# A change to a kernel

A Trainium2 kernel in Tile for eight cores. Each change is traced through the code before it is run; then its result is given, and at the end why.

## The inputs

From the reference program:

~~~python
kernel_name = 'mk_prb_d1_jaxref_r8_1e1753'
~~~

The reference program's inputs, by name, type and shape, before any split over the cores:

~~~text
L0_attn_X: bfloat16 [2, 2048, 128]
L0_attn_Wq: bfloat16 [4, 128, 128]
L0_attn_Wk: bfloat16 [4, 128, 128]
L0_attn_Wv: bfloat16 [4, 128, 128]
L0_attn_Wg: bfloat16 [4, 128, 128]
L0_attn_Wo: bfloat16 [4, 128, 128]
L0_attn_W1: bfloat16 [4, 128, 256]
L0_attn_W2: bfloat16 [4, 256, 128]
L0_attn_ln_scale: bfloat16 [128]
L0_attn_ln_bias: bfloat16 [128]
L0_attn_gn_scale: bfloat16 [4, 128]
L0_attn_gn_bias: bfloat16 [4, 128]
L0_ffn_wg: bfloat16 [128, 8]
L0_ffn_W1: bfloat16 [8, 128, 512]
L0_ffn_b1: bfloat16 [8, 512]
L0_ffn_W2: bfloat16 [8, 512, 128]
L0_ffn_b2: bfloat16 [8, 128]
~~~

## The kernel

This version passes the check below.

~~~python
from contextlib import nullcontext
import numpy as np
import ml_dtypes
from concourse import mybir
import concourse.bass as bass
F32 = mybir.dt.float32
F16 = mybir.dt.float16
I32 = mybir.dt.int32
BF = mybir.dt.bfloat16
ALU = mybir.AluOpType
ACT = mybir.ActivationFunctionType
AX = mybir.AxisListType
L, D, F, H, DH = 4, 128, 256, 8, 16
E, FE = 8, 512
EPS = 1e-5
CAP = int(4096 / 8 * 1.25) + 1
SLOTS = 128
NB, U = 4, 2
NU = NB // U
MAGIC = float(0x5F3759DF)
def input_shard_spec():
    return {"L0_attn_X": ("core_a", ("core_b", "hbm"), None)}
def _tables():
    f32 = np.float32
    gam = (1.0 - np.exp(np.linspace(np.log(1 / 32), np.log(1 / 64), H, dtype=f32))).astype(np.float64)
    t = np.arange(512, dtype=np.float64)
    gq = np.exp((t[:, None] - 256) * np.log(gam)[None, :])
    gk = np.exp(-(t[:, None] - 256) * np.log(gam)[None, :])
    inv = (1.0 / 10000.0 ** (np.arange(0, DH, 2, dtype=f32) / DH)).astype(f32)
    rot = np.zeros((8, 128, 2, 2, NB, 128), f32)
    for c in range(8):
        pos = (np.arange(512) + 512 * (c % 4)).astype(f32)
        ang = (pos[:, None] * inv[None, :]).astype(f32)
        cs, sn = np.cos(ang), np.sin(ang)
        cc = np.repeat(cs, 2, axis=1)
        sg = np.stack([-sn, sn], axis=-1).reshape(512, DH)
        for i, (g, s) in enumerate(((gq, 1.0), (gk, -1.0))):
            tc_ = (g[:, :, None] * cc[:, None, :]).reshape(NB, 128, D)
            ts_ = (g[:, :, None] * s * sg[:, None, :]).reshape(NB, 128, D)
            rot[c, :, i, 0] = tc_.transpose(1, 0, 2)
            rot[c, :, i, 1] = ts_.transpose(1, 0, 2)
    cb = np.zeros((128, 5, 128), f32)
    cb[:, 0] = np.eye(128)
    cb[:, 1] = np.triu(np.ones((128, 128)))
    hh = np.arange(128) // DH
    cb[:, 2] = hh[:, None] == hh[None, :]
    cb[:, 3] = 1.0
    pp, qq = np.arange(128), np.arange(32)
    for i in range(4):
        cb[:, 4, 32 * i:32 * i + 32] = pp[:, None] == 4 * qq[None, :] + i
    cf = np.zeros((8, 128, 80), f32)
    for c in range(8):
        for r in range(8):
            if r // 4 == c // 4 and r < c:
                cf[c, :, r] = (gam ** (512.0 * (c - r)))[hh]
            if r < c:
                cf[c, :, 8 + r] = 1.0
        cf[c, :, 16] = (hh % 2) == 0
        cf[c, :, 17] = (hh % 2) == 1
        cf[c, :, 18:26] = 8 - np.arange(8)
        cf[c, :, 26:34] = np.arange(128)[:, None] + 128 * np.arange(8)[None, :]
        cf[c, :, 34:42] = 128 * np.arange(8)
        cf[c, :, 48:80] = (hh % 2)[:, None] == (np.arange(32) // DH)[None, :]
    dwt = np.zeros((8, 128, 8, 128), f32)
    for c in range(8):
        for r in range(8):
            dwt[c, :, r] = np.diag(cf[c, :, r])
    sel = np.zeros((8, 8, 128), f32)
    for e in range(8):
        sel[e, e] = 1.0
    bf = ml_dtypes.bfloat16
    return rot.astype(bf), cb.astype(bf), cf, sel.astype(bf), dwt.astype(bf)
def kernel(tc, ins, outs):
    nc = tc.nc
    out = outs[0]
    rot_np, cb_np, cf_np, sel_np, dw_np = _tables()
    rot_d = nc.inline_tensor(rot_np, name="rot_tab")
    cb_d = nc.inline_tensor(cb_np, name="cb_tab")
    cf_d = nc.inline_tensor(cf_np, name="cf_tab")
    sel_d = nc.inline_tensor(sel_np, name="sel_tab")
    dw_d = nc.inline_tensor(dw_np, name="dw_tab")
    I = {k[3:]: v for k, v in ins.items()}
    V, A, P, T, S = nc.vector, nc.scalar, nc.gpsimd, nc.tensor, nc.sync
    grp = [list(range(8))]
    with tc.sbuf_pool(name="const", bufs=1) as cp, tc.sbuf_pool(name="work", bufs=2) as wp, \
            tc.psum_pool(name="px", bufs=1) as px, tc.psum_pool(name="pw", bufs=4) as pw:
        def bank(dt=F32):
            return pw.tile([128, 512 if dt == F32 else 1024], dt, tag="w", name="w")
        def mm(o, lhsT, rhs, start, stop=True):
            return T.matmul(o, lhsT=lhsT, rhs=rhs, start=start, stop=stop, skip_group_check=True)
        x = cp.tile([128, NB, D], BF, name="x")
        S.dma_start(out=x[:], in_=I["attn_X"][0].rearrange("(j p) d -> p j d", p=128))
        cb = cp.tile([128, 5, 128], BF, name="cb")
        vecb = cp.tile([128, 2 + 2 * L], BF, name="vecb")
        wqkv = cp.tile([128, L, 384], BF, name="wqkv")
        wg = cp.tile([128, L, D], BF, name="wg")
        wo = cp.tile([128, L, D], BF, name="wo")
        w1 = cp.tile([128, L, F], BF, name="w1")
        w2 = cp.tile([128, L, 2, D], BF, name="w2")
        rot = cp.tile([128, 2, 2, NB, 128], BF, name="rot")
        cf = cp.tile([128, 80], F32, name="cf")
        wgm = cp.tile([128, E], BF, name="wgm")
        sel = cp.tile([8, E, 128], BF, name="sel")
        b1r = cp.tile([E, FE], BF, name="b1r")
        b2r = cp.tile([E, D], BF, name="b2r")
        w1m = cp.tile([128, E, FE], BF, name="w1m")
        w2m = cp.tile([128, E, 4, D], BF, name="w2m")
        pid = S.partition_id()
        def ld(eng, dst, src):
            eng.dma_start(out=dst, in_=src)
        def ld_l(eng, dst, name, ls):
            eng.dma_start(out=dst, in_=I["attn_" + name][ls].rearrange("l d f -> d l f"))
        dw = cp.tile([128, 8, 128], BF, name="dw")
        l0, l1 = slice(0, 1), slice(1, L)
        ld(A, cb[:], cb_d[:, :, :])
        for i in range(2):
            ld(A, vecb[:, i:i + 1], I["attn_ln_" + ("scale", "bias")[i]][:].rearrange("(p o) -> p o", o=1))
        ld_l(A, wqkv[:, l0, 128:256], "Wk", l0)
        ld_l(S, wqkv[:, l0, 256:384], "Wv", l0)
        ld_l(S, wqkv[:, l0, 0:128], "Wq", l0)
        for i in (1, 0):
            ld(S, rot[:, i], rot_d[bass.ds(pid, 1), :, i].rearrange("o p s j f -> p (o s) j f"))
        ld(S, cf[:], cf_d[bass.ds(pid, 1), :, :].rearrange("o p f -> p (o f)"))
        ld_l(S, wg[:, l0], "Wg", l0)
        ld_l(S, wo[:, l0], "Wo", l0)
        for i in range(2):
            ld(S, vecb[:, 2 + i * L:2 + L + i * L], I["attn_gn_" + ("scale", "bias")[i]][:, :].rearrange("l p -> p l"))
        ld(S, dw[:], dw_d[bass.ds(pid, 1)].rearrange("o p r f -> p (o r) f"))
        ld_l(S, w1[:, l0], "W1", l0)
        ld(S, w2[:, l0], I["attn_W2"][l0].rearrange("l (c p) d -> p l c d", c=2))
        ld(S, wgm[:], I["ffn_wg"][:, :])
        for i, n in ((2, "Wv"), (1, "Wk"), (0, "Wq")):
            ld_l(S, wqkv[:, l1, 128 * i:128 * i + 128], n, l1)
        ld_l(S, wg[:, l1], "Wg", l1)
        ld_l(S, wo[:, l1], "Wo", l1)
        def late_loads(after):
            with tc.issue_after(after.ins):
                ld_l(A, w1[:, l1], "W1", l1)
                ld(A, w2[:, l1], I["attn_W2"][l1].rearrange("l (c p) d -> p l c d", c=2))
                ld(A, sel[:], sel_d[:, :, :])
                ld(A, b1r[:], I["ffn_b1"][:, :])
                ld(A, b2r[:], I["ffn_b2"][:, :])
                for g in range(2):
                    es = slice(4 * g, 4 * g + 4)
                    ld(A, w1m[:, es], I["ffn_W1"][es].rearrange("e d f -> d e f"))
                for g in range(2):
                    es = slice(4 * g, 4 * g + 4)
                    ld(A, w2m[:, es], I["ffn_W2"][es].rearrange("e (c p) d -> p e c d", c=4))
        ident, tri, bdm, ones, perm = (cb[:, i] for i in range(5))
        wtab, prior, par, keyc, pcol, e128 = (cf[:, a:b] for a, b in ((0, 8), (8, 16), (16, 18), (18, 26), (26, 34), (34, 42)))
        par32 = cf[:, 48:80]
        nhalf = cp.tile([128, NB], F32, name="nhalf")
        V.memset(nhalf[:], -0.5)
        zz = cp.tile([128, 256], BF, name="zz")
        V.memset(zz[:], 0.0)
        warm = cp.tile([128, 1], F32, name="warm")
        A.activation(warm[:], nhalf[:, 0:1], ACT.Gelu_apprx_tanh)
        st = cp.tile([128, NB, 6], F32, name="st0")
        mv = cp.tile([128, NB, 2], F32, name="mv0")
        for j in range(NB):
            V.bn_stats(st[:, j], x[:, j])
        for j in range(NB):
            V.bn_aggr(mv[:, j], st[:, j])
        ve = cp.tile([128, NB], F32, name="ve0")
        r0 = cp.tile([128, NB], F32, name="r0")
        v01 = cp.tile([128, NB], F32, name="v01")
        r01 = cp.tile([128, NB], F32, name="r01")
        V.tensor_scalar(v01[:], mv[:, :, 1], 1.0 + EPS, EPS * EPS, ALU.mult, ALU.add)
        for u in range(NU):
            js = slice(U * u, U * u + U)
            P.tensor_tensor(r01[:, js], v01[:, js], nhalf[:, js], ALU.pow)
        V.tensor_scalar(ve[:], mv[:, :, 1], EPS, None, ALU.add)
        pow0 = P.tensor_tensor(r0[:], ve[:], nhalf[:], ALU.pow)
        xh0 = cp.tile([128, NB, D], BF, name="xh0")
        for j in range(NB):
            xh_last = V.tensor_scalar(xh0[:, j], x[:, j], mv[:, j, 0:1], r01[:, j:j + 1], ALU.subtract, ALU.mult)
        vec = cp.tile([128, 2 + 2 * L], F32, name="vec")
        lns, lnb = vec[:, 0:1], vec[:, 1:2]
        V.tensor_copy(vec[:, 0:2], vecb[:, 0:2])
        iota_i = cp.tile([128, E * SLOTS], I32, name="iota_i")
        iota = cp.tile([128, E * SLOTS], F16, name="iota")
        wv = wqkv[:, :, 256:384].rearrange("p l (h v) -> p l h v", h=H)
        vm = cp.tile([128, L, H], F32, name="vm")
        wos = cp.tile([128, L, 2, D], BF, name="wos")
        wsum = cp.tile([128, L, 2], F32, name="wsum")
        wrow = cp.tile([128, L, 4], BF, name="wrow")
        w2s = cp.tile([128, L, 2], F32, name="w2s")
        wot = cp.tile([128, L, 2, D], F32, name="wot")
        def prep_v(l):
            V.tensor_reduce(vm[:, l], wv[:, l], axis=AX.X, op=ALU.add)
            V.tensor_scalar(vm[:, l], vm[:, l], 1.0 / DH, None, ALU.mult)
            V.tensor_tensor(wv[:, l], wv[:, l], vm[:, l].unsqueeze(2).to_broadcast([128, H, DH]), ALU.subtract)
        def prep_o(l):
            for k in range(2):
                V.tensor_scalar(wot[:, l, k], wo[:, l], vec[:, 2 + k * L + l:3 + k * L + l], 0.0, ALU.mult, ALU.add, accum_out=wsum[:, l, k:k + 1])
            V.tensor_scalar(wsum[:, l], wsum[:, l], 1.0 / D, None, ALU.mult)
            V.tensor_tensor(wos[:, l], wot[:, l], wsum[:, l].unsqueeze(2).to_broadcast([128, 2, D]), ALU.subtract)
            V.tensor_copy(wrow[:, l, 0:2], wsum[:, l])
            if l < L - 1:
                V.tensor_reduce(w2s[:, l], w2[:, l], axis=AX.X, op=ALU.add)
                V.tensor_scalar(w2s[:, l], w2s[:, l], 1.0 / D, None, ALU.mult)
                V.tensor_tensor(w2[:, l], w2[:, l], w2s[:, l].unsqueeze(2).to_broadcast([128, 2, D]), ALU.subtract)
                V.tensor_copy(wrow[:, l, 2:4], w2s[:, l])
        xres = [px.tile([128, U, D], F32, name=f"xres{u}") for u in range(NU)]
        bb = [px.tile([128, 512], F32, name=f"bb{u}") for u in range(NU)]
        for u in range(NU):
            mm(xres[u][:].rearrange("p j d -> p (j d)"), zz[:, 0:128], zz[:], True)
        xn = cp.tile([128, NB, D], BF, name="xn")
        def residual_init():
            for j in range(NB):
                V.tensor_scalar(xres[j // U][:, j % U], x[:, j], mv[:, j, 0:1], r0[:, j:j + 1], ALU.subtract, ALU.mult)
                A.activation(xn[:, j], xres[j // U][:, j % U], ACT.Copy)
        keep = {}
        def rms(u):
            X = xres[u]
            ss = wp.tile([128, 3], F32, name="ss", bufs=4)
            s6 = wp.tile([128, 6], F32, name="s6", bufs=4)
            sj = wp.tile([128, D], BF, name="sj")
            A.activation(sj[:], X[:, 1], ACT.Square, scale=float(D) ** -0.5, accum_out=ss[:, 2:3])
            V.bn_stats(s6[:], X[:, 0])
            V.bn_aggr(ss[:, 0:2], s6[:])
            v1 = wp.tile([128, U], F32, name="v1", bufs=4)
            V.tensor_scalar(v1[:], ss[:, 1:3], EPS, None, ALU.add)
            rr = wp.tile([128, U], F32, name="rr", bufs=4)
            P.tensor_tensor(rr[:], v1[:], nhalf[:, 0:U], ALU.pow)
            xh = wp.tile([128, U, D], BF, name="xh", bufs=3)
            V.tensor_tensor(xh[:], X[:], rr[:].unsqueeze(2).to_broadcast([128, U, D]), ALU.mult)
            return xh
        def transposed(xh, tp):
            tb = tp.bitcast(BF)
            for i in range(U):
                T.transpose(tb[:, 128 * i:128 * i + 128], xh[:, i], ident)
            xT_ = wp.tile([128, U * 128], BF, name="lnT", bufs=4)
            A.activation(xT_[:], tb[:, 0:U * 128], ACT.Identity, bias=lnb, scale=lns)
            return xT_
        def stage_a1(l, u):
            js = slice(U * u, U * u + U)
            W = U * 128
            xh = xh0[:, js] if l == 0 else rms(u)
            tq = bank()
            lnT = transposed(xh, tq[:, 256:384])
            kv = bb[u][:].rearrange("p (j f) -> p j f", j=U)
            qkv = wp.tile([128, U, 384], BF, name="qkv", bufs=4)
            for i in range(U):
                mm(kv[:, i], lnT[:, 128 * i:128 * i + 128], wqkv[:, l, 128:384], True)
            A.activation(qkv[:, :, 128:256], kv[:, :, 0:128], ACT.Copy)
            A.activation(qkv[:, :, 256:384], kv[:, :, 128:256], ACT.Copy)
            for i in range(U):
                mm(tq[:, 128 * i:128 * i + 128], lnT[:, 128 * i:128 * i + 128], wqkv[:, l, 0:128], True)
            A.activation(qkv[:, :, 0:128], tq[:, 0:W].rearrange("p (j f) -> p j f", j=U), ACT.Copy)
            rq = []
            for i, eng in ((1, V), (0, P)):
                ra = wp.tile([128, U, 128], BF, name=f"ra{i}", bufs=3)
                rb = wp.tile([128, U, 128], BF, name=f"rb{i}", bufs=3)
                src = qkv[:, :, 128 * i:128 * i + 128]
                eng.tensor_tensor(ra[:], src, rot[:, i, 0, js], ALU.mult)
                eng.tensor_tensor(rb[:].rearrange("p j (a s) -> p (j a) s", s=2), src.rearrange("p j (a s) -> p j a s", s=2)[:, :, :, ::-1],
                                  rot[:, i, 1, js].rearrange("p j (a s) -> p (j a) s", s=2), ALU.mult)
                rq.append((ra, rb))
            keep[l, u] = dict(lnT=lnT, qkv=qkv, rk=rq[0], rq=rq[1])
        def state_end(l):
            sp = bank()
            keep[l, "sp"] = sp
            for g in range(4):
                rows = slice(32 * g, 32 * g + 32)
                for i in range(NB):
                    kk = keep[l, i // U]
                    for a in range(2):
                        mm(sp[rows, 384:416], kk["rk"][a][:, i % U, rows], kk["qkv"][:, i % U, 256 + 32 * g:288 + 32 * g], i == 0 and a == 0, i == NB - 1 and a == 1)
            se_ = wp.tile([128, 32], BF, name="se_")
            V.tensor_tensor(se_[:], sp[:, 384:416], par32, ALU.mult)
            keep[l, "se"] = se_
        def state_prefix(l):
            sp = keep[l, "sp"]
            sm = wp.tile([128, NB - 1, 128], BF, name="sm", bufs=2)
            for b in range(NB - 1):
                for i in range(b + 1):
                    kk = keep[l, i // U]
                    for a in range(2):
                        mm(sp[:, 128 * b:128 * b + 128], kk["rk"][a][:, i % U], kk["qkv"][:, i % U, 256:384], i == 0 and a == 0, i == b and a == 1)
            V.tensor_tensor(sm[:], sp[:, 0:384].rearrange("p (b f) -> p b f", b=NB - 1), bdm.unsqueeze(1).to_broadcast([128, NB - 1, 128]), ALU.mult)
            keep[l, "sm"] = sm
        def exchange(l):
            ev = cp.tile([128, 8, 32], BF, name=f"ev{l}")
            se_ = keep[l, "se"]
            with tc.collective(replica_groups=grp, shared_outs=[ev[:]], sems=1) as cc:
                (recv,) = cc.sems
                inc = cc.remote_dma_broadcast_einops(ev[:], se_[:], remote_sem=recv, repeat="R p f -> S p R f")
                cc.wait_inc(recv, inc, acquire=[ev[:]])
            keep[l, "ev"] = ev
        def stage_a2(l, u):
            k = keep[l, u]
            W = U * 128
            qtp = bank()
            for c, r in ((W, k["rk"]), (0, k["rq"])):
                for i in range(U):
                    for a in range(2):
                        mm(qtp[:, c + 128 * i:c + 128 * i + 128], r[a][:, i], ident, a == 0, a == 1)
            qT = wp.tile([128, W], BF, name="qT", bufs=3)
            kT = wp.tile([128, 2, W], BF, name="kT", bufs=3)
            A.activation(kT[:, 0], qtp[:, W:2 * W], ACT.Copy, scale=par[:, 0:1])
            V.tensor_scalar(kT[:, 1], qtp[:, W:2 * W], par[:, 1:2], None, ALU.mult)
            A.activation(qT[:], qtp[:, 0:W], ACT.Copy)
            k["qT"] = qT
            ams = []
            for g in range(4):
                at = bank()
                rows = slice(32 * g, 32 * g + 32)
                for i in range(U):
                    for e in range(2):
                        c = 256 * i + 128 * e
                        mm(at[:, c:c + 128], kT[rows, e, 128 * i:128 * i + 128], qT[rows, 128 * i:128 * i + 128], True)
                am = wp.tile([128, 2 * U, 128], BF, name=f"am{g}", bufs=2)
                if g % 2 == 0:
                    V.tensor_tensor(am[:], at[:].rearrange("p (a n) -> p a n", n=128), tri.unsqueeze(1).to_broadcast([128, 2 * U, 128]), ALU.mult)
                else:
                    ar = wp.tile([128, 2 * U, 128], BF, name=f"ar{g}", bufs=2)
                    keep["a0"] = A.activation(ar[:], at[:].rearrange("p (a n) -> p a n", n=128), ACT.Copy)
                    P.affine_select(am[:], ar[:], pattern=[[0, 2 * U], [1, 128]], compare_op=ALU.is_ge, fill=0.0, base=0, channel_multiplier=-1)
                ams.append(am)
            gp = bank()
            mm(gp[:, 0:W], wg[:, l], k["lnT"][:], True)
            th = wp.tile([128, W], BF, name="th")
            A.activation(th[:], gp[:, 0:W], ACT.Tanh, scale=0.5)
            gT = wp.tile([128, W], BF, name="gT", bufs=4)
            V.scalar_tensor_tensor(gT[:], th[:], 1.0, gp[:, 0:W], ALU.add, ALU.mult)
            k["gT"] = gT
            y = bb[u]
            sm = keep[l, "sm"]
            first = True
            for i in range(U):
                j = U * u + i
                if j > 0:
                    mm(y[:, 128 * i:128 * i + 128], qT[:, 128 * i:128 * i + 128], sm[:, j - 1], first, False)
                    first = False
                for h in range(H):
                    mm(y[:, 128 * i + 16 * h:128 * i + 16 * h + 16], ams[h // 2][:, 2 * i + h % 2], k["qkv"][:, i, 256 + 16 * h:272 + 16 * h], first, False)
                    first = False
        def cross_state(l):
            ev = keep[l, "ev"]
            s0p = bank()
            for r in range(8):
                mm(s0p[:, 0:32], dw[:, r], ev[:, r], r == 0, r == 7)
            s0 = wp.tile([128, 128], BF, name="s0")
            V.tensor_tensor(s0[:].rearrange("p (g f) -> p g f", g=4), s0p[:, 0:32].unsqueeze(1).to_broadcast([128, 4, 32]), bdm.rearrange("p (g f) -> p g f", g=4), ALU.mult)
            keep[l, "s0"] = s0
        def stage_b(l, u, after):
            k = keep[l, u]
            y, qT, gT, s0 = bb[u], k["qT"], k["gT"], keep[l, "s0"]
            W = U * 128
            X = xres[u]
            for i in range(U):
                sl = slice(128 * i, 128 * i + 128)
                mm(y[:, sl], qT[:, sl], s0[:], False)
            sq = wp.tile([128, W], F32, name="sq")
            A.activation(sq[:], y[:, 0:W], ACT.Square)
            G = U * H
            gv = wp.tile([128, G], F32, name="gv")
            gr = V.tensor_reduce(gv[:], sq[:].rearrange("p (a v) -> p a v", v=DH), axis=AX.X, op=ALU.add)
            keep.setdefault("gv0", gr)
            V.tensor_scalar(gv[:], gv[:], 1.0 / DH, EPS, ALU.mult, ALU.add)
            gy = wp.tile([128, G], F32, name="gy")
            gt = wp.tile([128, G], F32, name="gt")
            V.tensor_scalar(gy[:].bitcast(I32), gv[:].bitcast(I32), -0.5, MAGIC, ALU.mult, ALU.add)
            for _ in range(2):
                V.tensor_tensor(gt[:], gy[:], gy[:], ALU.mult)
                V.scalar_tensor_tensor(gt[:], gt[:], -0.5, gv[:], ALU.mult, ALU.mult)
                V.scalar_tensor_tensor(gy[:], gt[:], 1.5, gy[:], ALU.add, ALU.mult)
            yn = wp.tile([128, W], BF, name="yn")
            V.tensor_tensor(yn[:].rearrange("p (a v) -> p a v", v=DH), y[:, 0:W].rearrange("p (a v) -> p a v", v=DH), gy[:].unsqueeze(2).to_broadcast([128, G, DH]), ALU.mult)
            ytp = y[:, 256:384].bitcast(BF)
            for i in range(U):
                T.transpose(ytp[:, 128 * i:128 * i + 128], yn[:, 128 * i:128 * i + 128], ident)
            yg = wp.tile([128, W], BF, name="yg")
            V.tensor_tensor(yg[:], ytp[:, 0:W], gT[:], ALU.mult)
            for i in range(U):
                sl = slice(128 * i, 128 * i + 128)
                mm(X[:, i], gT[:, sl], wos[:, l, 1], False, False)
                mm(X[:, i], yg[:, sl], wos[:, l, 0], False)
            if l == L - 1:
                for i in range(U):
                    sl = slice(128 * i, 128 * i + 128)
                    mm(y[:, i:i + 1], gT[:, sl], wrow[:, l, 1:2], i == 0, False)
                    mm(y[:, i:i + 1], yg[:, sl], wrow[:, l, 0:1], False)
                V.tensor_tensor(mean[u][:], mean[u][:], y[:, 0:U], ALU.add)
                js = slice(U * u, U * u + U)
                V.tensor_tensor(base[:, js], base[:, js], mean[u][:].unsqueeze(2).to_broadcast([128, U, D]), ALU.add)
            lnT = transposed(rms(u), y[:, 384:512])
            for c in range(2):
                mm(y[:, W * c:W * c + W], w1[:, l, 128 * c:128 * c + 128], lnT[:], True)
            hT = wp.tile([128, 2, W], BF, name="hT", bufs=3)
            with tc.issue_after(after.ins) if after else nullcontext():
                h_inst = A.activation(hT[:].rearrange("p c w -> p (c w)"), y[:, 0:2 * W], ACT.Gelu_apprx_tanh)
            for i in range(U):
                for c in range(2):
                    mm(X[:, i], hT[:, c, 128 * i:128 * i + 128], w2[:, l, c], False, c == 1)
            for i in range(U if l < L - 1 else 0):
                sl = slice(128 * i, 128 * i + 128)
                mm(y[:, i:i + 1], gT[:, sl], wrow[:, l, 1:2], i == 0, False)
                mm(y[:, i:i + 1], yg[:, sl], wrow[:, l, 0:1], False, False)
                for c in range(2):
                    mm(y[:, i:i + 1], hT[:, c, sl], wrow[:, l, 2 + c:3 + c], False, c == 1)
            mts = mean[u]
            if l == 0:
                V.tensor_copy(mts[:], y[:, 0:U])
            elif l < L - 1:
                V.tensor_tensor(mts[:], mts[:], y[:, 0:U], ALU.add)
            return h_inst
        base = cp.tile([128, NB, D], F32, name="base")
        mean = [cp.tile([128, U], F32, name=f"mean{u}") for u in range(NU)]
        def layer(l, after=None):
            for u in range(NU):
                stage_a1(l, u)
            state_end(l)
            exchange(l)
            state_prefix(l)
            for u in range(NU):
                stage_a2(l, u)
            if l == 0:
                late_loads(keep["a0"])
            cross_state(l)
            if l == 0:
                with tc.issue_after(xh_last.ins):
                    V.tensor_scalar(vec[:, 2:], vecb[:, 2:], 0.5, None, ALU.mult)
                    residual_init()
                    prep_o(0)
            hi_ = [stage_b(l, u, after) for u in range(NU)]
            if l == 0:
                with tc.issue_after(keep["gv0"].ins), tc.high_priority(offset=-2000):
                    for k in range(1, L):
                        prep_v(k)
                        prep_o(k)
            return hi_[-1]
        prep_v(0)
        layer(0)
        h1 = layer(1)
        with tc.high_priority(offset=-4000):
            xT_p = bank(BF)
            for j in range(NB):
                T.transpose(xT_p[:, 128 * j:128 * j + 128], x[:, j], ident)
            xT = cp.tile([128, 512], BF, name="xT")
            A.activation(xT[:], xT_p[:, 0:512], ACT.Copy)
            lg = bank()
            for j in range(NB):
                mm(lg[:, 8 * j:8 * j + 8], xT[:, 128 * j:128 * j + 128], wgm[:], j == 0)
            mm(lg[:, 32:40], ones, wgm[:], False)
            cs = cp.tile([128, E], F32, name="cs")
            V.tensor_copy(cs[:], lg[:, 32:40])
            lgs = cp.tile([128, NB, E], F32, name="lgs")
            V.tensor_tensor(lgs[:], cs[:].unsqueeze(1).to_broadcast([128, NB, E]), mv[:, :, 0:1].to_broadcast([128, NB, E]), ALU.mult)
            V.tensor_tensor(lgs[:], lg[:, 0:32].rearrange("p (j e) -> p j e", j=NB), lgs[:], ALU.subtract)
            V.tensor_tensor(lgs[:], lgs[:], r0[:].unsqueeze(2).to_broadcast([128, NB, E]), ALU.mult)
            mx = cp.tile([128, NB], F32, name="mx")
            V.tensor_reduce(mx[:], lgs[:], axis=AX.X, op=ALU.max)
            V.tensor_tensor(lgs[:], lgs[:], mx[:].unsqueeze(2).to_broadcast([128, NB, E]), ALU.subtract)
            tz = cp.tile([128, NB, E], F32, name="tz")
            A.activation(tz[:], lgs[:], ACT.Tanh, scale=0.5)
            den = cp.tile([128, NB, E], F32, name="den")
            V.tensor_scalar(den[:], tz[:], -1.0, 1.0, ALU.mult, ALU.add)
            V.reciprocal(den[:], den[:])
            V.scalar_tensor_tensor(tz[:], tz[:], 1.0, den[:], ALU.add, ALU.mult)
            sm_ = cp.tile([128, NB], F32, name="sm_")
            V.tensor_reduce(sm_[:], tz[:], axis=AX.X, op=ALU.add)
            cw = cp.tile([128, NB], F32, name="cw")
            V.reciprocal(cw[:], sm_[:])
            key = cp.tile([128, NB, E], F32, name="key")
            V.tensor_scalar(key[:], lgs[:], 0.0, None, ALU.is_ge)
            V.tensor_tensor(key[:], key[:], keyc.unsqueeze(1).to_broadcast([128, NB, E]), ALU.mult)
            V.tensor_reduce(mx[:], key[:], axis=AX.X, op=ALU.max)
            oh = cp.tile([128, NB, E], BF, name="oh")
            V.tensor_tensor(oh[:], key[:], mx[:].unsqueeze(2).to_broadcast([128, NB, E]), ALU.is_equal)
            cum = bank()
            for j in range(NB):
                mm(cum[:, 8 * j:8 * j + 8], tri, oh[:, j], j == 0, j == 0)
                for i in range(j):
                    mm(cum[:, 8 * j:8 * j + 8], ones, oh[:, i], False, i == j - 1)
            for i in range(NB):
                mm(cum[:, 32:40], ones, oh[:, i], False, i == 3)
            cnt = cp.tile([128, E], F32, name="cnt")
            V.tensor_copy(cnt[:], cum[:, 32:40])
            cums = cp.tile([128, NB, E], F32, name="cums")
            V.tensor_tensor(cums[:], cum[:, 0:32].rearrange("p (j e) -> p j e", j=NB), oh[:], ALU.mult)
            cnts = cp.tile([128, 8, E], F32, name="cnts")
            with tc.collective(replica_groups=grp, shared_outs=[cnts[:]], sems=1) as cc:
                (recv,) = cc.sems
                inc = cc.remote_dma_broadcast_einops(cnts[:], cnt[:], remote_sem=recv, repeat="R p f -> S p R f")
                cc.wait_inc(recv, inc, acquire=[cnts[:]])
            rk = cp.tile([128, NB], F32, name="rk")
            V.tensor_reduce(rk[:], cums[:], axis=AX.X, op=ALU.add)
            ok = cp.tile([128, NB], F32, name="ok")
            V.tensor_scalar(ok[:], rk[:], float(SLOTS), None, ALU.is_le)
            V.tensor_scalar(rk[:], rk[:], 1.0, None, ALU.subtract)
            se = cp.tile([128, NB, E], F32, name="se")
            V.tensor_tensor(se[:], oh[:], e128.unsqueeze(1).to_broadcast([128, NB, E]), ALU.mult)
            sb = cp.tile([128, NB], F32, name="sb")
            V.tensor_reduce(sb[:], se[:], axis=AX.X, op=ALU.add)
            slot = cp.tile([128, NB], F32, name="slot")
            V.tensor_tensor(slot[:], rk[:], sb[:], ALU.add)
            V.scalar_tensor_tensor(slot[:], slot[:], 1.0, ok[:], ALU.add, ALU.mult)
            V.tensor_scalar(slot[:], slot[:], -1.0, None, ALU.add)
            lo = cp.tile([128, NB], BF, name="lo")
            hi = cp.tile([128, NB], BF, name="hi")
            V.tensor_tensor(hi[:], sb[:], ok[:], ALU.mult)
            V.tensor_tensor(lo[:], slot[:], hi[:], ALU.subtract)
            ovm = cp.tile([128, 1], F32, name="ovm")
            V.tensor_reduce(ovm[:], cnt[:], axis=AX.X, op=ALU.max)
            ovi = cp.tile([128, 1], I32, name="ovi")
            V.tensor_copy(ovi[:], ovm[:])
            off = cp.tile([128, E], F32, name="off")
            V.tensor_tensor(cnts[:], cnts[:], prior.unsqueeze(2).to_broadcast([128, 8, E]), ALU.mult)
            V.tensor_reduce(off[:], cnts[:].rearrange("p r e -> p e r"), axis=AX.X, op=ALU.add)
            V.tensor_tensor(se[:], oh[:], off[:].unsqueeze(1).to_broadcast([128, NB, E]), ALU.mult)
            gate = cp.tile([128, NB], F32, name="gate")
            V.tensor_reduce(gate[:], se[:], axis=AX.X, op=ALU.add)
            V.tensor_tensor(gate[:], gate[:], rk[:], ALU.add)
            V.scalar_tensor_tensor(gate[:], gate[:], float(CAP), cw[:], ALU.is_lt, ALU.mult)
            P.iota(iota_i[:], pattern=[[1, E * SLOTS]], base=0, channel_multiplier=0)
            P.tensor_copy(iota[:], iota_i[:])
            pm = cp.tile([128, NB, E * SLOTS], BF, name="pm")
            for j in range(NB):
                V.tensor_scalar(pm[:, j], iota[:], slot[:, j:j + 1], None, ALU.is_equal)
            xg = cp.tile([128, E * SLOTS], BF, name="xg")
            for g in range(2):
                xp = bank()
                for j in range(NB):
                    mm(xp[:], xn[:, j], pm[:, j, 512 * g:512 * g + 512], j == 0, j == 3)
                A.activation(xg[:, 512 * g:512 * g + 512], xp[:], ACT.Copy)
            srp = bank()
            for j in range(NB):
                sl = slice(128 * j, 128 * j + 128)
                mm(srp[:, sl], hi[:, j:j + 1].to_broadcast([128, 128]), ident, j == 0, False)
                mm(srp[:, sl], lo[:, j:j + 1].to_broadcast([128, 128]), ident, False)
            srow = cp.tile([128, 512], F16, name="srow")
            A.activation(srow[:], srp[:], ACT.Copy)
            pt = cp.tile([128, E, 512], BF, name="pt")
            for e in range(E):
                V.tensor_scalar(pt[:, e], srow[:], pcol[:, e:e + 1], None, ALU.is_equal)
            ys = cp.tile([128, E, D], BF, name="ys")
            hss = []
            with tc.issue_after(h1.ins):
                for e in range(E):
                    hp = bank()
                    for c in range(4):
                        sl = slice(128 * c, 128 * c + 128)
                        mm(hp[:, sl], b1r[:, sl], sel[:, e], c == 0, False)
                        mm(hp[:, sl], w1m[:, e, sl], xg[:, 128 * e:128 * e + 128], False)
                    hs = wp.tile([128, 4, 128], BF, name="hsg", bufs=8)
                    gm = A.activation(hs[:].rearrange("p c s -> p (c s)"), hp[:], ACT.Gelu)
                    hss.append(hs)
            for q in range(4):
                yp = bank()
                for e in (2 * q, 2 * q + 1):
                    yq = yp[:, 128 * (e % 2):128 * (e % 2) + 128]
                    mm(yq, sel[:, e], b2r[:], e % 2 == 0, False)
                    for c in range(4):
                        mm(yq, hss[e][:, c], w2m[:, e, c], False, c == 3)
                A.activation(ys[:, 2 * q:2 * q + 2].rearrange("p e d -> p (e d)"), yp[:, 0:256], ACT.Copy)
                mo = bank()
            for j in range(NB):
                for e in range(E):
                    mm(mo[:, 128 * j:128 * j + 128], pt[:, e, 128 * j:128 * j + 128], ys[:, e], j == 0 and e == 0, e == 7)
            for j in range(NB):
                V.scalar_tensor_tensor(base[:, j], mo[:, 128 * j:128 * j + 128], gate[:, j:j + 1], x[:, j], ALU.mult, ALU.add)
        layer(2, gm)
        ovr = nc.values_load(ovi[0:1, 0:1], min_val=0, max_val=512)
        with tc.If(ovr > SLOTS):
            xnT_p = bank(BF)
            ohT_p = bank(BF)
            ohv = wp.tile([128, NB, E], BF, name="ohv", bufs=1)
            nok = wp.tile([128, NB], F32, name="nok", bufs=1)
            V.tensor_scalar(nok[:], ok[:], -1.0, 1.0, ALU.mult, ALU.add)
            V.tensor_tensor(ohv[:], oh[:], nok[:].unsqueeze(2).to_broadcast([128, NB, E]), ALU.mult)
            for j in range(NB):
                T.transpose(xnT_p[:, 128 * j:128 * j + 128], xn[:, j], ident)
                T.transpose(ohT_p[0:8, 128 * j:128 * j + 128], ohv[:, j], ident)
            xnT = wp.tile([128, 512], BF, name="xnT", bufs=1)
            V.tensor_copy(xnT[:], xnT_p[:, 0:512])
            ohT = wp.tile([8, 512], BF, name="ohT", bufs=1)
            V.tensor_copy(ohT[:], ohT_p[0:8, 0:512])
            mo = bank()
            for e in range(E):
                mk = bank()
                mm(mk[:], sel[:, e], ohT[:], True)
                xm = wp.tile([128, 512], BF, name="xm", bufs=1)
                V.tensor_tensor(xm[:], xnT[:], mk[:], ALU.mult)
                b1e = wp.tile([8, FE], BF, name="b1e", bufs=1)
                V.tensor_scalar(b1e[:], b1r[:], sel[:, e, 0:1], None, ALU.mult)
                for c in range(4):
                    hp = bank()
                    mm(hp[:], b1e[:, 128 * c:128 * c + 128], ohT[:], True, False)
                    mm(hp[:], w1m[:, e, 128 * c:128 * c + 128], xm[:], False)
                    hs = wp.tile([128, 512], BF, name="hs", bufs=2)
                    A.activation(hs[:], hp[:], ACT.Gelu)
                    mm(mo[:], w2m[:, e, c], hs[:], e == 0 and c == 0, False)
            mm(mo[:], b2r[:], ohT[:], False)
            mos = wp.tile([128, 512], BF, name="mos", bufs=1)
            V.tensor_copy(mos[:], mo[:])
            for j in range(NB):
                T.transpose(xnT_p[:, 128 * j:128 * j + 128], mos[:, 128 * j:128 * j + 128], ident)
            for j in range(NB):
                V.scalar_tensor_tensor(base[:, j], xnT_p[:, 128 * j:128 * j + 128], gate[:, j:j + 1], base[:, j], ALU.mult, ALU.add)
        layer(L - 1)
        allf = cp.tile([128, 8, 512], BF, name="allf")
        fo = cp.tile([128, 512], BF, name="fo")
        ov = out[:, :, :].flatten().rearrange("(r p f) -> p r f", r=8, p=128)
        for u in range(NU):
            fin = cp.tile([128, U, D], BF, name=f"fin{u}")
            V.tensor_tensor(fin[:], xres[u][:], base[:, U * u:U * u + U], ALU.add)
            pb = bank()
            for i in range(U):
                rows = slice(32 * (U * u + i), 32 * (U * u + i) + 32)
                for q in range(4):
                    mm(pb[rows, 128 * q:128 * q + 128], perm[:, 32 * q:32 * q + 32], fin[:, i], True)
            ps = slice(64 * u, 64 * u + 64)
            A.activation(fo[ps, 0:256], pb[ps, 0:256], ACT.Copy)
            V.tensor_copy(fo[ps, 256:512], pb[ps, 256:512])
        with tc.collective(replica_groups=grp, shared_outs=[allf[:]], sems=1) as cc:
            (recv,) = cc.sems
            inc = cc.remote_dma_broadcast_einops(allf[:], fo[:], remote_sem=recv, repeat="R p f -> S p R f")
            cc.wait_inc(recv, inc, acquire=[allf[:]])
        S.dma_start(out=ov[:, 0:4], in_=allf[:, 0:4])
        A.dma_start(out=ov[:, 4:8], in_=allf[:, 4:8])
~~~

## The check

Each version is built for the chip and then run in the instruction-level simulator with its race detector on. The run must end, and the outputs must be finite and agree with the reference within bounds. A version can fail by a data race, a semaphore race, a deadlock, NaN or inf, wrong values, a read of memory that it has not written, or a refusal by the build. The simulator fills memory that was never written with NaN and refuses most reads of bytes that still belong to an earlier tile. Tile gives a tile its slot at its first write; tiles of one tag take their slots in the order in which the code first writes them, while other ready work may be reordered; a deadlock over slots is found when the kernel is built.

## Change 1, to the kernel above

~~~diff
--- before.py
+++ after.py
@@ -83,9 +83,12 @@
     V, A, P, T, S = nc.vector, nc.scalar, nc.gpsimd, nc.tensor, nc.sync
     grp = [list(range(8))]
     with tc.sbuf_pool(name="const", bufs=1) as cp, tc.sbuf_pool(name="work", bufs=2) as wp, \
-            tc.psum_pool(name="px", bufs=1) as px, tc.psum_pool(name="pw", bufs=4) as pw:
+            tc.psum_pool(name="px", bufs=1) as px, tc.psum_pool(name="pw", bufs=4) as pw, \
+            tc.psum_pool(name="pm", bufs=1) as pmo:
         def bank(dt=F32):
             return pw.tile([128, 512 if dt == F32 else 1024], dt, tag="w", name="w")
+        def mbank(dt=F32):
+            return pmo.tile([128, 512 if dt == F32 else 1024], dt, tag="m", name="m")
         def mm(o, lhsT, rhs, start, stop=True):
             return T.matmul(o, lhsT=lhsT, rhs=rhs, start=start, stop=stop, skip_group_check=True)
         x = cp.tile([128, NB, D], BF, name="x")
@@ -129,14 +132,15 @@
         ld_l(S, w1[:, l0], "W1", l0)
         ld(S, w2[:, l0], I["attn_W2"][l0].rearrange("l (c p) d -> p l c d", c=2))
         ld(S, wgm[:], I["ffn_wg"][:, :])
-        for i, n in ((2, "Wv"), (1, "Wk"), (0, "Wq")):
-            ld_l(S, wqkv[:, l1, 128 * i:128 * i + 128], n, l1)
+        ld_l(S, wqkv[:, l1, 256:384], "Wv", l1)
+        ld_l(S, wo[:, l1], "Wo", l1)
+        ld(S, w2[:, l1], I["attn_W2"][l1].rearrange("l (c p) d -> p l c d", c=2))
+        ld_l(S, wqkv[:, l1, 128:256], "Wk", l1)
+        ld_l(S, wqkv[:, l1, 0:128], "Wq", l1)
         ld_l(S, wg[:, l1], "Wg", l1)
-        ld_l(S, wo[:, l1], "Wo", l1)
+        ld_l(S, w1[:, l1], "W1", l1)
         def late_loads(after):
             with tc.issue_after(after.ins):
-                ld_l(A, w1[:, l1], "W1", l1)
-                ld(A, w2[:, l1], I["attn_W2"][l1].rearrange("l (c p) d -> p l c d", c=2))
                 ld(A, sel[:], sel_d[:, :, :])
                 ld(A, b1r[:], I["ffn_b1"][:, :])
                 ld(A, b2r[:], I["ffn_b2"][:, :])
@@ -151,7 +155,7 @@
         par32 = cf[:, 48:80]
         nhalf = cp.tile([128, NB], F32, name="nhalf")
         V.memset(nhalf[:], -0.5)
-        zz = cp.tile([128, 256], BF, name="zz")
+        zz = cp.tile([128, 512], BF, name="zz")
         V.memset(zz[:], 0.0)
         warm = cp.tile([128, 1], F32, name="warm")
         A.activation(warm[:], nhalf[:, 0:1], ACT.Gelu_apprx_tanh)
@@ -192,19 +196,21 @@
             V.tensor_tensor(wv[:, l], wv[:, l], vm[:, l].unsqueeze(2).to_broadcast([128, H, DH]), ALU.subtract)
         def prep_o(l):
             for k in range(2):
-                V.tensor_scalar(wot[:, l, k], wo[:, l], vec[:, 2 + k * L + l:3 + k * L + l], 0.0, ALU.mult, ALU.add, accum_out=wsum[:, l, k:k + 1])
+                A.activation(wot[:, l, k], wo[:, l], ACT.Copy, scale=vec[:, 2 + k * L + l:3 + k * L + l], accum_out=wsum[:, l, k:k + 1])
             V.tensor_scalar(wsum[:, l], wsum[:, l], 1.0 / D, None, ALU.mult)
             V.tensor_tensor(wos[:, l], wot[:, l], wsum[:, l].unsqueeze(2).to_broadcast([128, 2, D]), ALU.subtract)
             V.tensor_copy(wrow[:, l, 0:2], wsum[:, l])
             if l < L - 1:
-                V.tensor_reduce(w2s[:, l], w2[:, l], axis=AX.X, op=ALU.add)
+                for k in range(2):
+                    wj = wp.tile([128, D], BF, name="wj")
+                    A.activation(wj[:], w2[:, l, k], ACT.Copy, accum_out=w2s[:, l, k:k + 1])
                 V.tensor_scalar(w2s[:, l], w2s[:, l], 1.0 / D, None, ALU.mult)
                 V.tensor_tensor(w2[:, l], w2[:, l], w2s[:, l].unsqueeze(2).to_broadcast([128, 2, D]), ALU.subtract)
                 V.tensor_copy(wrow[:, l, 2:4], w2s[:, l])
-        xres = [px.tile([128, U, D], F32, name=f"xres{u}") for u in range(NU)]
+        xall = px.tile([128, NB, D], F32, name="xall")
+        xres = [xall[:, U * u:U * u + U] for u in range(NU)]
         bb = [px.tile([128, 512], F32, name=f"bb{u}") for u in range(NU)]
-        for u in range(NU):
-            mm(xres[u][:].rearrange("p j d -> p (j d)"), zz[:, 0:128], zz[:], True)
+        mm(xall[:].rearrange("p j d -> p (j d)"), zz[:, 0:128], zz[:], True)
         xn = cp.tile([128, NB, D], BF, name="xn")
         def residual_init():
             for j in range(NB):
@@ -224,7 +230,7 @@
             rr = wp.tile([128, U], F32, name="rr", bufs=4)
             P.tensor_tensor(rr[:], v1[:], nhalf[:, 0:U], ALU.pow)
             xh = wp.tile([128, U, D], BF, name="xh", bufs=3)
-            V.tensor_tensor(xh[:], X[:], rr[:].unsqueeze(2).to_broadcast([128, U, D]), ALU.mult)
+            V.tensor_tensor(xh[:], X, rr[:].unsqueeze(2).to_broadcast([128, U, D]), ALU.mult)
             return xh
         def transposed(xh, tp):
             tb = tp.bitcast(BF)
@@ -424,23 +430,22 @@
                     V.tensor_scalar(vec[:, 2:], vecb[:, 2:], 0.5, None, ALU.mult)
                     residual_init()
                     prep_o(0)
+            if l < L - 1:
+                with tc.high_priority(offset=-300):
+                    prep_v(l + 1)
+                    prep_o(l + 1)
             hi_ = [stage_b(l, u, after) for u in range(NU)]
-            if l == 0:
-                with tc.issue_after(keep["gv0"].ins), tc.high_priority(offset=-2000):
-                    for k in range(1, L):
-                        prep_v(k)
-                        prep_o(k)
             return hi_[-1]
         prep_v(0)
         layer(0)
         h1 = layer(1)
         with tc.high_priority(offset=-4000):
-            xT_p = bank(BF)
+            xT_p = mbank(BF)
             for j in range(NB):
                 T.transpose(xT_p[:, 128 * j:128 * j + 128], x[:, j], ident)
             xT = cp.tile([128, 512], BF, name="xT")
             A.activation(xT[:], xT_p[:, 0:512], ACT.Copy)
-            lg = bank()
+            lg = mbank()
             for j in range(NB):
                 mm(lg[:, 8 * j:8 * j + 8], xT[:, 128 * j:128 * j + 128], wgm[:], j == 0)
             mm(lg[:, 32:40], ones, wgm[:], False)
@@ -469,7 +474,7 @@
             V.tensor_reduce(mx[:], key[:], axis=AX.X, op=ALU.max)
             oh = cp.tile([128, NB, E], BF, name="oh")
             V.tensor_tensor(oh[:], key[:], mx[:].unsqueeze(2).to_broadcast([128, NB, E]), ALU.is_equal)
-            cum = bank()
+            cum = mbank()
             for j in range(NB):
                 mm(cum[:, 8 * j:8 * j + 8], tri, oh[:, j], j == 0, j == 0)
                 for i in range(j):
@@ -521,11 +526,11 @@
                 V.tensor_scalar(pm[:, j], iota[:], slot[:, j:j + 1], None, ALU.is_equal)
             xg = cp.tile([128, E * SLOTS], BF, name="xg")
             for g in range(2):
-                xp = bank()
+                xp = mbank()
                 for j in range(NB):
                     mm(xp[:], xn[:, j], pm[:, j, 512 * g:512 * g + 512], j == 0, j == 3)
                 A.activation(xg[:, 512 * g:512 * g + 512], xp[:], ACT.Copy)
-            srp = bank()
+            srp = mbank()
             for j in range(NB):
                 sl = slice(128 * j, 128 * j + 128)
                 mm(srp[:, sl], hi[:, j:j + 1].to_broadcast([128, 128]), ident, j == 0, False)
@@ -539,7 +544,7 @@
             hss = []
             with tc.issue_after(h1.ins):
                 for e in range(E):
-                    hp = bank()
+                    hp = mbank()
                     for c in range(4):
                         sl = slice(128 * c, 128 * c + 128)
                         mm(hp[:, sl], b1r[:, sl], sel[:, e], c == 0, False)
@@ -548,14 +553,14 @@
                     gm = A.activation(hs[:].rearrange("p c s -> p (c s)"), hp[:], ACT.Gelu)
                     hss.append(hs)
             for q in range(4):
-                yp = bank()
+                yp = mbank()
                 for e in (2 * q, 2 * q + 1):
                     yq = yp[:, 128 * (e % 2):128 * (e % 2) + 128]
                     mm(yq, sel[:, e], b2r[:], e % 2 == 0, False)
                     for c in range(4):
                         mm(yq, hss[e][:, c], w2m[:, e, c], False, c == 3)
                 A.activation(ys[:, 2 * q:2 * q + 2].rearrange("p e d -> p (e d)"), yp[:, 0:256], ACT.Copy)
-                mo = bank()
+                mo = mbank()
             for j in range(NB):
                 for e in range(E):
                     mm(mo[:, 128 * j:128 * j + 128], pt[:, e, 128 * j:128 * j + 128], ys[:, e], j == 0 and e == 0, e == 7)
@@ -605,7 +610,7 @@
         ov = out[:, :, :].flatten().rearrange("(r p f) -> p r f", r=8, p=128)
         for u in range(NU):
             fin = cp.tile([128, U, D], BF, name=f"fin{u}")
-            V.tensor_tensor(fin[:], xres[u][:], base[:, U * u:U * u + U], ALU.add)
+            V.tensor_tensor(fin[:], xres[u], base[:, U * u:U * u + U], ALU.add)
             pb = bank()
             for i in range(U):
                 rows = slice(32 * (U * u + i), 32 * (U * u + i) + 32)
~~~

### Trace

1. The hunks, in order.
- New PSUM pool `pm`, bufs=1, with tag `m` handed out by `mbank()`.
- Layers 1 to 3 loads reordered on the sync queue; `w1` and `w2` for those layers leave `late_loads`.
- `zz` grows from 256 to 512 bf16 columns.
- `prep_o` moves two reductions to ScalarE with `accum_out`; new work tag `wj`.
- `xres0` and `xres1` become halves of one PSUM tile `xall`, with a single initial matmul.
- `X[:]` and `xres[u][:]` become `X` and `xres[u]`.
- `prep_v`/`prep_o` for layer l+1 are traced in layer l before `stage_b`, offset -300; the `gv0` block goes.
- MoE tiles `xT_p`, `lg`, `cum`, `xp`, `srp`, `hp`, `yp`, `mo` move to `mbank`.

2. PSUM space. Before: `xres0`, `xres1`, `bb0`, `bb1` at one bank each, plus 4 of `pw`, is 8. After: `xall` is 4*128*4 = 2048 bytes, one bank; `bb0` and `bb1` are two; `pw` 4; `pm` 1. Sum 8, the chip's count. Both `mbank` shapes, 512 fp32 and 1024 bf16, are 2048 bytes. It fits exactly.

3. Does the single slot of tag `m` lock up? First writes in code order: `xT_p`, `lg`, `cum`, `xp`, `xp`, `srp`, eight `hp`, four `yp`, `mo`.
- First trips: `xT_p` is last read by the Copy into `xT`; `lg` is written from `xT`. `lg` is last read by `cs` and the subtract into `lgs`; `cum` needs `oh`, which comes from those.
- Middle: `cum` ends at `cnt` and `cums`. The first `xp` ends at the Copy into `xg[:, 0:512]`, then the second takes the bank. `srp` ends at `srow`.
- Each `hp` ends at its Gelu into `hsg`, which has 8 buffers for 8 live tiles, so no Gelu needs a later `yp`.
- Last: each `yp` ends at the Copy into `ys`. `mo` is requested four times inside the q loop, but only the last is written; a slot is taken at first write, so the three others hold nothing. The surviving `mo` is first written after all four `yp`.
At no point are two `m` tiles needed live together.

4. Separating the tags removes the order that tag `w` forced between MoE and layer 2. Can the edges now cycle? `with tc.issue_after(h1.ins)` holds the expert Gelus behind layer 1's last `hT`; `layer(2, gm)` holds layer 2's `hT` activations behind the last expert Gelu. MoE consumes `x`, `xn`, `mv`, `r0` and expert weights, all independent of layer 2. Its only work tag is `hsg`. It therefore finishes without layer 2, and the edge is one way. Layer 2 does not touch `base`, which is first read after MoE writes it, in the overflow block or layer 3.

5. `xall` bits. `mm(xall[:]..., zz[:, 0:128], zz[:], True)`: K=128, M=128, N=512, one bank, legal. Its start clears the bank's bits and sets all 512 columns. Could a second start clear half? Only `residual_init` (VectorE data) and `stage_b` follow, the latter with `mm(X[:, i], ..., False)` throughout. By the Trainium skill's PSUM page, VectorE writes do not change the bits, so matmuls add onto the residual in both halves. The `[128, 512]` `zz` covers columns 256 to 511 too.

6. Sharing the bank puts PE on u=1 beside VectorE and ScalarE reads of u=0, in the same quadrants. The skill's PSUM page makes that a collision unless ordered. Both halves are slices of one tile, and Tile serializes two engines on the same bank within a tensor even for disjoint columns. The sharing costs overlap, not safety.

7. Slices as operands: `xres[u]` is `[128, 2, 128]`; `X[:, 1]`, `X[:, i]` and `xres[j // U][:, j % U]` give `[128, 128]`. j=0 gives column block 0, j=2 gives `xres[1][:, 0]` = block 2, j=3 block 3. The former `[:]` uses in `rms` and `fin` are both changed; `rr` broadcast to `[128, U, D]` matches.

8. `prep_o` on ScalarE. `A.activation(wot[:, l, k], wo[:, l], ACT.Copy, scale=vec[...], accum_out=wsum[...])`: fp32 [128,1] scale, SBUF operands, fp32 sum. The skill's activation-table page says the accumulator adds the fp32 results along the free dim and scale may be a per-partition pointer, so it equals the VectorE product sum. For `w2`, two Copies of `[128, 128]` give `w2s[:, l, 0]` and `[1]`, the same as a reduction over X of `[128, 2, 128]`. The bf16 rounding goes to `wj` only. `wj` has two slots, is never read, and is released after its writer.

9. Who writes `vec[:, 2:]` before the moved `prep_o(1)`? In layer 0 the `vec` scaling by 0.5 is traced first, in the block just above. `wo`, `w2`, `wqkv` for layers 1 to 3 are loaded at the top, before any traced reader. Trips: l=0 prepares 0 (own block) and 1; l=1 prepares 2; l=2 prepares 3; l=3 none. `prep_v(l+1)` precedes `stage_a1(l+1)`, and `prep_o` precedes the `stage_b(l+1)` reads of `wos`, `w2`, `wrow`. Each layer is centred once.

10. The moved DMAs keep their source and destination patterns and only change queue, ACT to SP; both are HWDGE with no cast. The remaining `late_loads` still precede `sel`, `b1r`, `w1m`, `w2m` readers. Collectives keep their buffers and semaphores. SBUF grows by 512 bytes for `zz` and 512 for `wj`, too small to matter.

11. Weighing. Step 5 was the most likely place for wrong values and closes by the 512-wide `zz`; step 3 was the most likely deadlock and closes because each `m` tile's last reader precedes the next one's first write. The riskiest new access is the accumulation in the shared `xall` bank, closed by the lone `start=True` matmul over all columns and by Tile's same-tensor bank ordering. The forecast is a pass, with some remaining doubt over the freer interleaving of MoE and layer 2.

Verdict before the run: it passes the check (chance of passing: 85 in 100).

### Result

The version passed the check.

## Why change 1 passed

A near version read memory that it had not written, or went out of bounds:

~~~text
concourse.bass_interp.WorkerFailure: Worker process crashed during simulation: 1 (exit code 1), 2 (exit code 1), 3 (exit code 1), 4 (exit code 1), 5 (exit code 1), 6 (exit code 1), 7 (exit code 1), 8 (exit code 1)
Worker 1 raised RuntimeError: Attempt to read data for sbuf tensor vec_183 (id: 33) accessed memory that's uninitialized
(The other workers' errors are in this exception's `raised`, and on stderr.)
~~~

From that version to this one:

~~~diff
--- before.py
+++ after.py
@@ -425,8 +425,4 @@
             if l == 0:
                 late_loads(keep["a0"])
-            if l < L - 1:
-                with tc.high_priority(offset=-300):
-                    prep_v(l + 1)
-                    prep_o(l + 1)
             cross_state(l)
             if l == 0:
@@ -435,4 +431,8 @@
                     residual_init()
                     prep_o(0)
+            if l < L - 1:
+                with tc.high_priority(offset=-300):
+                    prep_v(l + 1)
+                    prep_o(l + 1)
             hi_ = [stage_b(l, u, after) for u in range(NU)]
             return hi_[-1]
~~~

The place closest to breaking is the new call of `prep_o(l + 1)` at l = 0. Its line `A.activation(wot[:, l, k], wo[:, l], ACT.Copy, scale=vec[:, 2 + k * L + l:3 + k * L + l], ...)` reads columns of `vec` from 2 up. At the top only `V.tensor_copy(vec[:, 0:2], vecb[:, 0:2])` fills `vec`; the rest is written by `V.tensor_scalar(vec[:, 2:], vecb[:, 2:], 0.5, ...)` inside `layer(0)`. In the passing version the call stands after that write, so Tile sees a read after a write and makes the ScalarE read wait.

The near version places the two calls before `cross_state(l)`, ahead of that write. Tile takes dependencies from the traced order, so the read had no earlier writer, and worker 1's message names it: tensor `vec_183`, "memory that's uninitialized". All eight workers crashed; the errors of the other seven are not printed. The message names only the tensor, but the code leaves one reader: besides `lns` and `lnb`, which are columns 0 and 1, only `prep_o` reads `vec`, and of its calls only `prep_o(1)` is traced ahead of the write. The rule comes from the code and from Tile's tracing of accesses in program order.

The other risks close too: `xall` gets one start over 512 columns from the widened `zz`, and no last reader of a tag `m` tile needs a later tile of that tag.

The trace in hindsight. Step 9 decided it: it asked who writes `vec[:, 2:]` before the moved `prep_o(1)` and found the scaling "traced first, in the block just above". The near version's message shows that this order is what counts.

Recounted: 1 + 2 + 4 + 1 = 8 banks in step 2; 19 first writes of tag `m` in step 3; 512 bytes for `zz` and 512 for two `wj` slots in step 10. 

The doubt left in step 11, over the freer interleaving of MoE and layer 2, is settled for the simulator by the pass; a chip run was not run.

To carry over. When a preparation call is moved earlier in a Tile kernel, check for each operand it reads that the filling write is traced before the new place, column range by column range, since a partial earlier write of the same tile does not cover the rest.
